# A change to a kernel

A Trainium2 kernel in raw Bass. Each change is traced through the code before it is run; then its result is given, and at the end why.

## The inputs

The reference program's inputs, by name, type and shape:

~~~text
x: float32 [1250, 512]
src: int32 [21250]
dst: int32 [21250]
edge_attr_64: float32 [21250, 64]
L0_gnn_W1: float32 [1088, 512]
L0_gnn_b1: float32 [512]
L0_gnn_W2: float32 [512, 512]
L0_gnn_b2: float32 [512]
L0_gnn_W3: float32 [1024, 512]
L0_gnn_b3: float32 [512]
L0_gnn_W4: float32 [512, 512]
L0_gnn_b4: float32 [512]
L0_gnn_gamma: float32 [512]
L0_gnn_beta: float32 [512]
L1_gnn_W_l: float32 [512, 512]
L1_gnn_b_l: float32 [512]
L1_gnn_W_r: float32 [512, 512]
L1_gnn_gamma: float32 [512]
L1_gnn_beta: float32 [512]
L2_gnn_W1: float32 [512, 512]
L2_gnn_b1: float32 [512]
L2_gnn_W2: float32 [512, 512]
L2_gnn_b2: float32 [512]
L3_gnn_W1: float32 [512, 512]
L3_gnn_b1: float32 [512]
L3_gnn_W2: float32 [512, 512]
L3_gnn_b2: float32 [512]
~~~

## The kernel

This version passes the check below. Parts that the changes do not touch are left out, as marked.

~~~python
import concourse.bass as bass
from concourse import mybir
from contextlib import ExitStack
F32 = mybir.dt.float32
F32R = mybir.dt.float32r
F16 = mybir.dt.float16
I32 = mybir.dt.int32
ACT = mybir.ActivationFunctionType
ALU = mybir.AluOpType
AX = mybir.AxisListType
P = 128
N = 1250
D = 512
KD = D // P
E = 21250
ED = 64
R = -(-N // P)
NP = R * P
LASTR = N - (R - 1) * P
TE = 4
BE = TE * P
NB = -(-E // BE)
# ... lines 23 to 27 left out
SRC_CHUNKS = [(0, 427), (427, 427), (854, NP - 854)]
# ... lines 29 to 31 left out
class Blk:
    def __init__(self, k, lead, half, it2=None, total=NB):
        self.k, self.it2, self.total = k, it2, total
        self.lead, self.half = lead, half
    def at(self, off):
        return Blk(self.k + off, self.lead, self.half, self.it2, self.total)
    def real(self):
        return self.it2 is not None or 0 <= self.k < self.total
    def count(self, per, part=None):
        return self.lead * per + (self.k * per + (per if part is None else part))
# ... lines 42 to 44 left out
    def slot(self):
        return self.k % 2
    def number(self):
        return self.k if self.it2 is None else self.it2 + self.k
FIRST_STEP, LOOP_FROM, LOOP_TO, LAST_STEP = -3, 4, NB - 5, NB + 1
assert (LOOP_TO - LOOP_FROM + 1) % 2 == 0
def steps(eng, p, body):
    lead, half = eng.snap(p * NB), eng.snap(p * (NB // 2))
# ... lines 53 to 61 left out
def cols(r, n=D):
    return bass.ds(r * n, n)
def gnn(nc, x, src, dst, eaT, w0a, w0b, w0c, b01, w02, b02, w03, b03, w04, b04, g0, be0,
        w1l, b1l, w1r, g1, be1, w21, b21, w22, b22, w31, b31, w32, b32, out):
    top = ExitStack()
    with top:
        def sb(name, shape, dt=F32, ctx=top):
            return ctx.enter_context(nc.sbuf_tensor(name, shape, dt))
        def pb(name, shape, ctx):
            return ctx.enter_context(nc.psum_tensor(name, shape, F32))
        def sem(name):
            return top.enter_context(nc.semaphore(name))
        def dram(name, shape):
            return nc.dram_tensor(name, shape, F32, kind="Internal").ap()
        p_dram = dram("p_dram", [NP, D])
        q_dram = dram("q_dram", [NP, D])
# ... lines 78 to 84 stand in the diff
        nrdeg = sb("nrdeg", [P, R])
        has = sb("has", [P, R])
        eps_col = sb("eps_col", [P, 1])
        half_pi = sb("half_pi", [P, 1])
        relT = sb("relT", [P, TE, NB])
        srcT = sb("srcT", [P, TE, NB])
        idx_all = sb("idx_all", [P, NB * 2 * TE], I32)
        base_f = sb("base_f", [1, NB])
        base_i = sb("base_i", [1, NB], I32)
# ... lines 94 to 99 stand in the diff
            src_f = sb("src_f", [NB, BE], F32, ctx)
            rel_f = sb("rel_f", [NB, BE], F32, ctx)
            dstc_f = sb("dstc_f", [NB, BE], F32, ctx)
# ... lines 103 to 107 left out
            w_raw = sb("w_raw", [P, 2 * KD, D], F32, ctx)
            w_hi = sb("w_hi", [P, 2 * KD, D], F32R, ctx)
            w_lo = sb("w_lo", [P, 2 * KD, D], F32R, ctx)
            b1_bc = sb("b1_bc", [P, D], F32, ctx)
            zeros = sb("zeros", [P, NP], F32, ctx)
# ... lines 113 to 129 left out
            with nc.Block() as block:
# ... lines 131 to 156 left out
                def _(pool):
# ... lines 158 to 160 left out
                    nc.gpsimd.affine_select(out=ident[:, :], in_=ident[:, :], compare_op=ALU.not_equal, fill=1.0, base=0,
                                            pattern=[[-1, P]], channel_multiplier=1).then_inc(ident_ready, 1)
                @block.vector
                def _(dve_):
# ... lines 165 to 201 left out
                    def bias(cnt, u, reuse):
# ... lines 203 to 220 left out
                def _(act):
# ... lines 222 to 233 left out
                    def high(cnt, u):
                        act.wait_ge(t_ready, cnt)
                        nc.scalar.copy(xT_hi[:, u, :], ps_t[u][:, :]).then_inc(hi_ready, 1)
# ... lines 237 to 261 left out
                def _(pe):
# ... lines 263 to 269 left out
                    def turn(cnt, u):
                        pe.wait_ge(xs_ready, cnt)
                        for k in range(KD):
                            last = nc.tensor.transpose(ps_t[u][:, k * P:(k + 1) * P], xs[:, u, k * P:(k + 1) * P], ident[:, :])
                        last.then_inc(t_ready, 1)
                    def products(cnt, u, reuse):
                        pe.wait_ge(lo_ready, cnt)
                        for j, (ps, ready, evac) in enumerate(((ps_p, p_ready, p_evac), (ps_q, q_ready, q_evac))):
                            if reuse is not None:
                                pe.wait_ge(evac, reuse)
                            for k in range(KD):
                                for i, (a, w) in enumerate(((xT_hi, w_hi), (xT_hi, w_lo), (xT_lo, w_hi))):
                                    last = nc.tensor.matmul(ps[:, :], a[:, u, k * P:(k + 1) * P], w[:, j * KD + k, :],
                                                            start=(k == 0 and i == 0), stop=(k == KD - 1 and i == 2))
                            last.then_inc(ready, 1)
                    turn(1, 0)
                    turn(2, 1)
                    pe.wait_ge(w_split, 2)
                    products(1, 0, None)
                    turn(3, 0)
                    products(2, 1, 1)
                    with pe.Fori(1, R // 2 - 1) as h:
                        turn(h * 2 + 2, 1)
                        products(h * 2 + 1, 0, h * 2)
                        turn(h * 2 + 3, 0)
                        products(h * 2 + 2, 1, h * 2 + 1)
                    turn(R, 1)
                    products(R - 1, 0, R - 2)
# ... lines 298 to 304 stand in the diff
        for layer, (w_x, w_m, vecs) in enumerate(layers, 1):
            if layer > 1:
                with nc.Block() as block:
# ... lines 308 to 311 left out
            mean_layer(nc, sb, pb, sem, sems, layer, ident, eps_col, X, rdeg, nrdeg, has, slow, adjT_dram, w_x, w_m, vecs, out)
def edge_phase(nc, sb, pb, sem, ident, half_pi, relT, srcT, idx_all, base_f, base_i, npass,
               p_dram, q_dram, agg_dram, adj_dram, eaT, w0c, w02, b02):
    with ExitStack() as ctx:
        w_raw = sb("e_w_raw", [P, KD, D], F32, ctx)
# ... lines 317 to 326 stand in the diff
        idx = sb("idx", [P, 2, 2 * TE], I32, ctx)
# ... lines 328 to 350 stand in the diff
        ea_in = [sem(f"edge_ea_in{i}") for i in range(2)]
        p_in = [sem(f"edge_p_in{i}") for i in range(2)]
        q_in = [sem(f"edge_q_in{i}") for i in range(2)]
        def passes(eng, body):
            n = eng.value_load(npass[0:1, 0:1], min_val=1, max_val=MAXPASS)
            with eng.Fori(0, n) as p:
                body(p)
                eng.wait_ge(summed, p * (NB * 32) + NB * 32)
                eng.sem_inc(turn, 1)
        with nc.Block() as block:
            @block.sync
            def _(sp):
# ... lines 363 to 369 stand in the diff
                        if b.at(-2).real():
                            sp.wait_ge(ea_ready, b.at(-2).count(1))
                        for half in range(2):
                            sp.dma_start(ea_raw[half * ED:(half + 1) * ED, b.slot, :],
                                         eaT[:, bass.ds(b.number() * BE, BE)]).then_inc(ea_in[b.slot], 16)
                def one_pass(p):
                    steps(sp, p, step)
                passes(sp, one_pass)
            @block.gpsimd
            def _(pool):
# ... lines 380 to 387 stand in the diff
                def step(s):
                    b = s.at(3)
                    if b.real():
                        if b.at(-2).real():
                            wait(x1_ready, b.at(-2).count(TE))
                        g.tensor_copy(idx[:, b.slot, :], idx_all[:, bass.ds(b.number() * (2 * TE), 2 * TE)]).then_inc(idx_ready, 1)
                        wait(idx_ready, b.count(1))
                        for c in range(TE):
                            g.indirect_dma_start(G[:, b.slot, c * D:(c + 1) * D], None, p_dram,
                                                 bass.IndirectOffsetOnAxis(ap=idx[:, b.slot, c:c + 1], axis=0)).then_inc(p_in[b.slot], 16)
                        wait(p_in[b.slot], b.slot_count(16 * TE))
                        for c in range(TE):
                            g.indirect_dma_start(G[:, b.slot, c * D:(c + 1) * D], None, q_dram,
                                                 bass.IndirectOffsetOnAxis(ap=idx[:, b.slot, TE + c:TE + c + 1], axis=0),
                                                 compute_op=ALU.add).then_inc(q_in[b.slot], 16)
                    b = s.at(-1)
                    if b.real():
                        for half in range(2):
# ... lines 406 to 411 left out
                            g.tensor_tensor(m_lo[:, c], m2[:, c], m_hi[:, c].bitcast(F32), ALU.subtract).then_inc(m_ready, 1)
                    b = s.at(-2)
                    if b.real():
                        if b.at(-1).real():
                            wait(summed, b.at(-1).count(32))
                        wait(adj_evac, b.count(len(SRC_CHUNKS)))
                        wait(agg_evac, b.count(1))
                        row = g.value_load(base_i[0:1, bass.ds(b.number(), 1)], min_val=0, max_val=NP)
                        g.dma_start(adj_dram[bass.ds(row, P), :], adj_sb[:, b.slot, :], accum_op=ALU.add).then_inc(summed, 16)
                        g.dma_start(agg_dram[bass.ds(row, P), :], agg_sb[:, b.slot, :], accum_op=ALU.add).then_inc(summed, 16)
                def one_pass(p):
                    wait(shifted, p + 1)
                    steps(pool, p, step)
                passes(pool, one_pass)
            def passes_dve(dve_, body):
                v = nc.vector
                n = dve_.value_load(npass[0:1, 0:1], min_val=1, max_val=MAXPASS)
                with dve_.Fori(0, n) as p:
                    body(p)
# ... lines 431 to 488 stand in the diff
                        if b.at(-2).real():
                            dve_.wait_ge(pre_ready, b.at(-2).count(TE))
                        v.tensor_copy(ea_parts[:, b.slot, :], ea_raw[:, b.slot, :]).then_inc(ea_hi, 1)
                        dve_.wait_ge(ea_hi, b.count(1))
                        v.tensor_tensor(ea_parts[ED:P, b.slot, :], ea_raw[ED:P, b.slot, :],
                                        ea_parts[ED:P, b.slot, :].bitcast(F32), ALU.subtract).then_inc(ea_ready, 1)
                dve_.sem_inc(shifted, 1)
                def one_pass(p):
                    steps(dve_, p, step)
                passes_dve(dve_, one_pass)
# ... lines 499 to 508 stand in the diff
                            act.wait_ge(summed, b.at(-2).count(32))
# ... lines 510 to 620 stand in the diff
                passes(pe, one_pass)
def row_steps(eng, first, last, lo, hi, body):
    for k in range(first, lo):
# ... lines 624 to 626 left out
    for k in range(hi + 1, last + 1):
        body(Blk(k, 0, 0, total=R))
def three_products(nc, ps, a_hi, a_lo, w_hi, w_lo, first, last):
    for k in range(KD):
        for i, (a, w) in enumerate(((a_hi, w_hi), (a_hi, w_lo), (a_lo, w_hi))):
            ins = nc.tensor.matmul(ps[:, :], a[:, k * P:(k + 1) * P], w[:, k, :], start=(first and k == 0 and i == 0),
                                   stop=(last and k == KD - 1 and i == 2))
# ... lines 634 to 640 stand in the diff
        w_hi, w_lo = sb("n0_w_hi", [P, 3 * KD, D], F32R, ctx), sb("n0_w_lo", [P, 3 * KD, D], F32R, ctx)
        b3, b4 = sb("b3", [P, D], F32, ctx), sb("b4", [P, D], F32, ctx)
# ... lines 643 to 646 left out
        adj_in, adjT_sb = sb("adj_in", [P, NP], F32, ctx), sb("adjT_sb", [P, NP], F32, ctx)
# ... lines 648 to 650 left out
        sd, rs = sb("n0_sd", [P, 1], F32, ctx), sb("n0_rs", [P, 1], F32, ctx)
        mdeg, mdeg1, gt = sb("mdeg", [P, 1], F32, ctx), sb("mdeg1", [1, 1], F32, ctx), sb("gt", [1, 1], F32, ctx)
# ... lines 653 to 658 stand in the diff
            sem("n0_" + n) for n in (
                "w_in", "c_in", "w_split", "xs_ready", "T_ready", "hi_ready", "lo_ready", "z_out", "z_ready", "sig", "atan",
                "t_ready", "a_in", "aT_ready", "aT_evac", "aT_out", "d_ready", "dve", "deg_tr", "us_ready", "u_T", "u_hi",
                "u_lo", "y_ready", "y_used", "sd_ready", "turn", "ag_in", "c_dve", "mv_ready")]
# ... lines 663 to 668 stand in the diff
                    sp.dma_start(t[:, :], bcast(b)).then_inc(c_in, 16)
                def step(s):
                    b = s.at(1)
                    if b.real():
                        if b.k > 0 or b.it2 is not None:
                            sp.wait_ge(T_ready, b.at(-1).count(1))
                        sp.dma_start(ag[:, :], agg_dram[bass.ds(b.number() * P, P), :]).then_inc(ag_in, 16)
                        if b.k > 0 or b.it2 is not None:
                            sp.wait_ge(aT_ready, b.at(-1).count(1))
                            sp.wait_ge(d_ready, b.at(-1).count(1))
                        sp.dma_start(adj_in[:, :], adj_dram[bass.ds(b.number() * P, P), :]).then_inc(a_in, 16)
                    if s.real():
                        sp.wait_ge(aT_evac, s.count(1))
                        sp.dma_start(adjT_dram[bass.ds(s.number() * P, P), :], adjT_sb[:, :]).then_inc(aT_out, 16)
                row_steps(sp, -1, R - 1, 0, R - 2, step)
                sp.wait_ge(aT_out, 16 * R)
            @block.scalar
            def _(act):
# ... lines 687 to 692 stand in the diff
                        if b.k > 0 or b.it2 is not None:
                            act.wait_ge(T_ready, b.at(-1).count(1))
                            act.sem_inc(turn, 1)
                        a.copy(xs[:, :], X[:, cols(b.number())]).then_inc(xs_ready, 1)
                    if s.real():
                        act.wait_ge(aT_ready, s.count(1))
                        if s.k > 0 or s.it2 is not None:
                            act.wait_ge(aT_out, s.at(-1).count(16))
                        a.copy(adjT_sb[:, :], ps_adj[:, :]).then_inc(aT_evac, 1)
                row_steps(act, -1, R - 1, 1, R - 2, step)
                act.wait_ge(z_ready, R)
                for h in range(2):
                    c = slice(h * (R // 2) * D, (h + 1) * (R // 2) * D)
                    a.activation(TH[:, c], Z[:, c], ACT.Sigmoid, scale=-1.0).then_inc(sig, 1)
                    act.wait_ge(sig, h + 1)
                    a.activation(TH[:, c], TH[:, c], ACT.Arctan).then_inc(atan, 1)
                for h in range(2):
                    c = slice(h * (R // 2) * D, (h + 1) * (R // 2) * D)
                    act.wait_ge(atan, h + 1)
                    a.activation(TH[:, c], TH[:, c], ACT.Sin, scale=-2.0, bias=half_pi[:, :]).then_inc(t_ready, 1)
                def step2(s):
                    act.wait_ge(u_T, s.count(1))
                    a.copy(T_hi[0][:, :], ps_T[0][:, :]).then_inc(u_hi, 1)
                    for j in range(2):
                        act.wait_ge(mv_ready, s.count(2, j + 1))
                        a.activation(sd[:, :], mv[:, 1:2], ACT.Sqrt, bias=eps_col[:, :]).then_inc(sd_ready, 1)
                row_steps(act, 0, R - 1, 0, R - 1, step2)
# ... lines 720 to 725 stand in the diff
                def z_of(b):
                    dve_.wait_ge(z_out, b.count(1))
                    v.tensor_tensor(Z[:, cols(b.number())], ps_out[:, :], b3[:, :], ALU.add).then_inc(z_ready, 1)
                def step(s):
                    if s.real():
                        dve_.wait_ge(T_ready, s.count(1))
                        for i in range(2):
                            v.tensor_copy(T_hi[i][:, :], ps_T[i][:, :]).then_inc(hi_ready, 1)
                            dve_.wait_ge(hi_ready, s.count(2, i + 1))
                            v.tensor_tensor(T_lo[i][:, :], ps_T[i][:, :], T_hi[i][:, :].bitcast(F32), ALU.subtract).then_inc(lo_ready, 1)
                        dve_.wait_ge(a_in, s.count(16))
                        dve_.sem_inc(turn, 1)
                        v.tensor_reduce(deg[:, bass.ds(s.number(), 1)], adj_in[:, :], AX.X, ALU.add).then_inc(d_ready, 1)
                    if s.k >= 1 or s.it2 is not None:
                        z_of(s.at(-1))
                row_steps(dve_, 0, R, 1, R - 1, step)
                v.wait_ge(d_ready, R)
                v.tensor_reduce(mdeg[:, :], deg[:, :], AX.X, ALU.max).then_inc(deg_tr, 1)
# ... lines 744 to 795 left out
            def _(pe):
                t = nc.tensor
                def step(s):
                    pe.wait_ge(xs_ready, s.count(1))
                    pe.wait_ge(ag_in, s.count(16))
                    for ps, src_ in ((ps_T[0], xs), (ps_T[1], ag)):
                        for k in range(KD):
                            last = t.transpose(ps[:, k * P:(k + 1) * P], src_[:, k * P:(k + 1) * P], ident[:, :])
                    last.then_inc(T_ready, 1)
                    pe.wait_ge(a_in, s.count(16))
                    if s.k > 0 or s.it2 is not None:
                        pe.wait_ge(aT_evac, s.at(-1).count(1))
                    for k in range(R):
                        last = t.transpose(ps_adj[:, k * P:(k + 1) * P], adj_in[:, k * P:(k + 1) * P], ident[:, :])
                    last.then_inc(aT_ready, 1)
                    if s.k > 0 or s.it2 is not None:
                        pe.wait_ge(z_ready, s.at(-1).count(1))
                    pe.wait_ge(lo_ready, s.count(2))
                    three_products(nc, ps_out, T_hi[0], T_lo[0], w_hi[:, 0:KD, :], w_lo[:, 0:KD, :], True, False)
                    three_products(nc, ps_out, T_hi[1], T_lo[1], w_hi[:, KD:2 * KD, :], w_lo[:, KD:2 * KD, :], False, True).then_inc(z_out, 1)
# ... lines 816 to 819 left out
                def step2(s):
                    pe.wait_ge(us_ready, s.count(1))
                    for k in range(KD):
                        last = t.transpose(ps_T[0][:, k * P:(k + 1) * P], us[:, k * P:(k + 1) * P], ident[:, :])
# ... lines 824 to 831 left out
def mean_layer(nc, sb, pb, sem, sems, layer, ident, eps_col, X, rdeg, nrdeg, has, slow, adjT_dram, w_x, w_m, vecs, out):
    n_ = f"n{layer}_"
    with ExitStack() as ctx:
# ... lines 835 to 850 left out
        if layer == 1:
# ... lines 852 to 854 left out
            mean, scale = sb("mean", [P, D], F32, ctx), sb("scale", [P, D], F32, ctx)
# ... lines 856 to 861 left out
        with nc.Block() as block:
            @block.sync
            def _(sp):
# ... lines 865 to 868 left out
                def step(s):
                    if past(s.at(-1)):
                        sp.wait_ge(m_out, s.at(-1).count(1))
                    sp.dma_start(adjT[:, :], adjT_dram[bass.ds(s.number() * P, P), :]).then_inc(a_in, 16)
# ... lines 873 to 881 left out
            def _(act):
# ... lines 883 to 889 left out
                def step(s):
                    if s.real():
                        for i in range(2):
                            if i == 0:
                                act.wait_ge(T_ready, s.count(1))
                            a.copy(T_hi[i][:, :], ps_T[i][:, :]).then_inc(hi_ready, 1)
                    b = s.at(1)
                    if b.real():
                        if past(b.at(-1)):
                            act.wait_ge(T_ready, b.at(-1).count(1))
                            act.sem_inc(turn, 1)
                        a.copy(xs[:, :], X[:, cols(b.number())]).then_inc(xs_ready, 1)
                    if layer != 1 and past(s.at(-1)):
                        deviation(s.at(-1))
# ... lines 904 to 919 left out
            def _(pool):
                if layer == 1:
# ... lines 922 to 924 left out
                    g.affine_select(out=valid[:, :], in_=ones[:, :], compare_op=ALU.is_ge, fill=0.0, base=LASTR - 1,
                                    pattern=[[0, P]], channel_multiplier=-1).then_inc(valid_ready, 1)
            @block.vector
            def _(dve_):
# ... lines 929 to 987 left out
                def step(s):
                    if s.real():
                        low(s)
                    if past(s.at(-1)) and s.at(-1).real():
                        finish(s.at(-1))
                    if s.at(1).real():
                        mean_of(s.at(1))
# ... lines 995 to 1017 left out
            def _(pe):
                t = nc.tensor
                is_slow = pe.value_load(slow[0:1, 0:1], min_val=0, max_val=1)
                def sums(b):
                    pe.wait_ge(a_in, b.count(16))
                    if past(b.at(-1)):
                        pe.wait_ge(ms_ready, b.at(-1).count(1))
                    pe.sem_inc(turn, 1)
                    with pe.If(is_slow):
                        products_of(b, F32)
                    with pe.Else():
                        products_of(b, F32R)
                def products_of(b, dt):
                    for k in range(R):
                        for i, xx in enumerate((X_hi, X_lo)):
                            last = t.matmul(ps_m[:, :], adjT[:, k * P:(k + 1) * P].bitcast(dt), xx[:, cols(k)].bitcast(dt),
                                            start=(k == 0 and i == 0), stop=(k == R - 1 and i == 1))
                    last.then_inc(m_out, 1)
                def turn_both(b):
                    pe.wait_ge(xs_ready, b.count(1))
                    pe.wait_ge(ms_ready, b.count(1))
                    for ps, src_ in ((ps_T[0], xs), (ps_T[1], ms)):
                        for k in range(KD):
                            last = t.transpose(ps[:, k * P:(k + 1) * P], src_[:, k * P:(k + 1) * P], ident[:, :])
# ... lines 1042 to 1048 left out
                def step(s):
                    if s.real():
                        turn_both(s)
                    if s.at(1).real():
                        sums(s.at(1))
                    if s.real():
                        products(s)
# ... lines 1056 to 1098 left out
~~~

## The check

Each version is built for the chip and then run in the instruction-level simulator with its race detector on. The run must end, and the outputs must be finite and agree with the reference within bounds. A version can fail by a data race, a semaphore race, a deadlock, NaN or inf, wrong values, a read of memory that it has not written, or a refusal by the build. The simulator fills memory that was never written with NaN and refuses most reads of bytes that still belong to an earlier tile. The race detector takes semaphore waits and drains, with what follows from them, as order. Queue order serves between TensorE's matmuls and transposes, except in the row-tile case below; on another engine it does not order a compute instruction's write after an earlier compute instruction's read, whatever the distance. It also counts as data races, when nothing orders them, two engines on one PSUM bank and 32-partition quadrant, reads included; two matmuls from different row tiles of one tiling mode into one bank and quadrant; and two Pool instructions in which different Q7 cores both read or both write the same 16 partitions, the cores being counted from each operand's start partition. A wait on an engine's compute instruction covers its earlier compute instructions. Most reads of SBUF or PSUM bytes last written under another tensor's name are refused, padding included.

## Change 1, to the kernel above

~~~diff
--- before.py
+++ after.py
@@ -78,7 +78,6 @@
         agg_dram = dram("agg_dram", [DROWS, D])
         adj_dram = dram("adj_dram", [DROWS, NP])
         adjT_dram = dram("adjT_dram", [R * P, NP])
-        X = sb("X", [P, R * D])
         ident = sb("ident", [P, P])
         deg = sb("deg", [P, R])
         rdeg = sb("rdeg", [P, R])
@@ -94,6 +93,7 @@
         npass = sb("npass", [1, 1], I32)
         slow = sb("slow", [1, 1], I32)
         with ExitStack() as ctx:
+            X = sb("X0", [P, R * D], F32, ctx)
             dst_i = sb("dst_i", [NB, BE], I32, ctx)
             src_i = sb("src_i", [NB, BE], I32, ctx)
             dst_f = sb("dst_f", [NB, BE], F32, ctx)
@@ -298,7 +298,8 @@
                     products(R, 1, R - 1)
         edge_phase(nc, sb, pb, sem, ident, half_pi, relT, srcT, idx_all, base_f, base_i, npass,
                    p_dram, q_dram, agg_dram, adj_dram, eaT, w0c, w02, b02)
-        first_layer(nc, sb, pb, sem, ident, half_pi, eps_col, X, deg, rdeg, nrdeg, has, slow, agg_dram,
+        X = sb("X", [P, R * D])
+        first_layer(nc, sb, pb, sem, ident, half_pi, eps_col, X, x, deg, rdeg, nrdeg, has, slow, agg_dram,
                     adj_dram, adjT_dram, w03, b03, w04, b04, g0, be0)
         sems = [sem("mean_" + n) for n in MEAN_SEMS]
         layers = ((w1r, w1l, [b1l, g1, be1]), (w21, w22, [b21, b22]), (w31, w32, [b31, b32]))
@@ -317,10 +318,7 @@
         w2_hi, w2_lo = sb("w2_hi", [P, KD, D], F32R, ctx), sb("w2_lo", [P, KD, D], F32R, ctx)
         wc_raw = sb("wc_raw", [P, D], F32, ctx)
         wc_hi, wc_lo = sb("wc_hi", [P, D], F32R, ctx), sb("wc_lo", [P, D], F32R, ctx)
-        b2_raw, b2_t = sb("b2_raw", [2, D], F32, ctx), sb("b2_t", [2, D], F32, ctx)
-        b2_hi, b2_parts = sb("b2_hi", [2, D], F32R, ctx), sb("b2_parts", [2, D], F32R, ctx)
-        part, part_sign = sb("part", [2, 1], F32, ctx), sb("part_sign", [2, 1], F32, ctx)
-        ones2 = sb("ones2", [2, P], F32R, ctx)
+        b2 = sb("b2", [P, D], F32, ctx)
         iota_src = sb("iota_src", [P, NP], F16, ctx)
         ea_raw = sb("ea_raw", [P, 2, BE], F32, ctx)
         ea_parts = sb("ea_parts", [P, 2, BE], F32R, ctx)
@@ -328,23 +326,23 @@
         G = sb("G", [P, 2, TE * D], F32, ctx)
         x1 = sb("x1", [P, 2, TE * D], F32, ctx)
         h1 = sb("h1", [P, 2, TE * D], F32, ctx)
-        hT_hi = sb("hT_hi", [P, TE, D], F32R, ctx)
-        hT_lo = sb("hT_lo", [P, TE, D], F32R, ctx)
+        hT_hi = sb("hT_hi", [P, 2, D], F32R, ctx)
+        hT_lo = sb("hT_lo", [P, 2, D], F32R, ctx)
+        x2 = sb("x2", [P, 2, TE * D], F32, ctx)
         m2 = sb("m2", [P, TE * D], F32, ctx)
         m_hi, m_lo = sb("m_hi", [P, TE * D], F32R, ctx), sb("m_lo", [P, TE * D], F32R, ctx)
-        oh_src = sb("oh_src", [P, TE, NP], F16, ctx)
-        oh_win = sb("oh_win", [P, TE, P], F16, ctx)
-        oh_winr = sb("oh_winr", [P, TE, P], F32R, ctx)
+        oh_src = sb("oh_src", [P, 2, TE, NP], F16, ctx)
+        oh_win = sb("oh_win", [P, 2, TE, P], F16, ctx)
+        oh_winr = sb("oh_winr", [P, 2, TE, P], F32R, ctx)
         agg_sb = sb("agg_sb", [P, 2, D], F32, ctx)
         adj_sb = sb("adj_sb", [P, 2, NP], F32, ctx)
-        ps_x2 = pb("ps_x2", [P, TE * D], ctx)
-        ps_pre, ps_tr = pb("ps_pre", [P, D], ctx), pb("ps_tr", [P, D], ctx)
+        ps_pre, ps_tr, ps_x2 = ([pb(f"{n}{i}", [P, D], ctx) for i in range(2)] for n in ("ps_pre", "ps_tr", "ps_x2"))
         ps_adj, ps_agg = pb("ps_adj", [P, D], ctx), pb("ps_agg", [P, D], ctx)
-        (w_in, iota_ready, pool_const, w_split, dve, pre_ready, x1_ready, sig1, atan1, t1_ready, h1_ready, tr_ready,
+        (w_in, iota_ready, x2_evac, w_split, dve, pre_ready, x1_ready, sig1, atan1, t1_ready, h1_ready, tr_ready,
          hi_ready, hT_ready, x2_ready, sig2, atan2, t2_ready, m2_ready, mhi_ready, m_ready, oh_ready, adj_ready,
          adj_evac, agg_ready, agg_evac, summed, ea_hi, ea_ready, idx_ready, shifted, turn) = [
             sem("edge_" + n) for n in (
-                "w_in", "iota_ready", "pool_const", "w_split", "dve", "pre_ready", "x1_ready", "sig1", "atan1", "t1_ready",
+                "w_in", "iota_ready", "x2_evac", "w_split", "dve", "pre_ready", "x1_ready", "sig1", "atan1", "t1_ready",
                 "h1_ready", "tr_ready", "hi_ready", "hT_ready", "x2_ready", "sig2", "atan2", "t2_ready", "m2_ready",
                 "mhi_ready", "m_ready", "oh_ready", "adj_ready", "adj_evac", "agg_ready", "agg_evac", "summed",
                 "ea_hi", "ea_ready", "idx_ready", "shifted", "turn")]
@@ -363,7 +361,7 @@
                 sp.dma_start(w_raw[:, :, :], w02.rearrange("(k p) d -> p k d", p=P)).then_inc(w_in, 16)
                 for half in range(2):
                     sp.dma_start(wc_raw[half * ED:(half + 1) * ED, :], w0c).then_inc(w_in, 16)
-                    sp.dma_start(b2_raw[half:half + 1, :], b02.rearrange("(a d) -> a d", a=1)).then_inc(w_in, 16)
+                sp.dma_start(b2[:, :], bcast(b02)).then_inc(w_in, 16)
                 def step(s):
                     b = s.at(3)
                     if b.real():
@@ -380,8 +378,6 @@
                 g = nc.gpsimd
                 g.iota(iota_src[:, :], pattern=[[1, NP]], base=0, channel_multiplier=0,
                        allow_small_or_imprecise_dtypes=True).then_inc(iota_ready, 1)
-                g.iota(part[:, :], pattern=[[0, 1]], base=0, channel_multiplier=1,
-                       allow_small_or_imprecise_dtypes=True).then_inc(pool_const, 1)
                 def wait(s, v):
                     pool.wait_ge(s, v)
                     pool.sem_inc(turn, 1)
@@ -431,58 +427,53 @@
                     dve_.wait_ge(summed, p * (NB * 32) + NB * 32)
                     v.tensor_scalar(relT[:, :, :], relT[:, :, :], float(P), None, ALU.subtract)
                     v.tensor_scalar(base_f[:, :], base_f[:, :], float(P), float(NP), ALU.add, ALU.min).then_inc(dve, 1)
-                    dve_.wait_ge(dve, p + 2)
+                    dve_.wait_ge(dve, p + 1)
                     v.tensor_copy(base_i[:, :], base_f[:, :]).then_inc(shifted, 1)
             @block.vector
             def _(dve_):
                 v = nc.vector
-                v.memset(ones2[:, :].bitcast(F32), 1.0)
-                dve_.wait_ge(w_in, 16 * 5)
-                dve_.wait_ge(w_split, 3)
+                dve_.wait_ge(w_in, 16 * 4)
+                dve_.wait_ge(w_split, 2)
                 v.tensor_tensor(w2_lo[:, :, :], w_raw[:, :, :], w2_hi[:, :, :].bitcast(F32), ALU.subtract)
-                v.tensor_tensor(wc_lo[:, :], wc_raw[:, :], wc_hi[:, :].bitcast(F32), ALU.subtract)
-                dve_.wait_ge(pool_const, 1)
-                v.tensor_scalar(part_sign[:, :], part[:, :], -2.0, 1.0, ALU.mult, ALU.add)
-                v.tensor_scalar(b2_t[:, :], b2_raw[:, :], part[:, 0:1], None, ALU.mult).then_inc(dve, 1)
-                dve_.wait_ge(dve, 1)
-                v.scalar_tensor_tensor(b2_parts[:, :], b2_hi[:, :].bitcast(F32), part_sign[:, 0:1], b2_t[:, :],
-                                       ALU.mult, ALU.add).then_inc(w_split, 1)
+                v.tensor_tensor(wc_lo[:, :], wc_raw[:, :], wc_hi[:, :].bitcast(F32), ALU.subtract).then_inc(w_split, 1)
                 dve_.wait_ge(iota_ready, 1)
-                def one_hots(b):
+                def step(s):
                     for c in range(TE):
-                        i = b.number()
-                        v.tensor_scalar(oh_src[:, c, :], iota_src[:, :], srcT[:, c, bass.ds(i, 1)], None, ALU.is_equal)
-                        v.tensor_scalar(oh_win[:, c, :], iota_src[:, 0:P], relT[:, c, bass.ds(i, 1)], None, ALU.is_equal)
-                        last = v.tensor_scalar(oh_winr[:, c, :], iota_src[:, 0:P], relT[:, c, bass.ds(i, 1)], None, ALU.is_equal)
-                    last.then_inc(oh_ready, 1)
-                def step(s):
-                    for c in range(TE):
+                        b, e = (s, c - 1) if c > 0 else (s.at(-1), TE - 1)
+                        if b.real():
+                            dve_.wait_ge(x2_ready, b.count(TE, e + 1))
+                            v.tensor_tensor(x2[:, b.slot, cols(e)], ps_x2[e % 2][:, :], b2[:, :], ALU.add).then_inc(x2_evac, 1)
                         b = s.at(2)
                         if b.real():
                             if c == 0:
                                 dve_.wait_ge(q_in[b.slot], b.slot_count(16 * TE))
                             dve_.wait_ge(pre_ready, b.count(TE, c + 1))
-                            v.tensor_tensor(x1[:, b.slot, cols(c)], ps_pre[:, :], G[:, b.slot, cols(c)], ALU.add).then_inc(x1_ready, 1)
-                        if s.real():
-                            dve_.wait_ge(tr_ready, s.count(TE, c + 1))
-                            v.tensor_copy(hT_hi[:, c, :], ps_tr[:, :]).then_inc(hi_ready, 1)
-                            dve_.wait_ge(hi_ready, s.count(TE, c + 1))
-                            v.tensor_tensor(hT_lo[:, c, :], ps_tr[:, :], hT_hi[:, c, :].bitcast(F32), ALU.subtract).then_inc(hT_ready, 1)
-                    b = s.at(-1)
-                    if b.real():
-                        for c in range(TE):
-                            if c % 2 == 0:
-                                dve_.wait_ge(t2_ready, b.count(2, c // 2 + 1))
-                            v.tensor_tensor(m2[:, cols(c)], ps_x2[:, cols(c)], m2[:, cols(c)], ALU.mult).then_inc(m2_ready, 1)
-                        if b.at(-1).real():
-                            dve_.wait_ge(agg_ready, b.at(-1).count(1))
-                        one_hots(b)
-                    b = s.at(1)
-                    if b.real():
-                        dve_.wait_ge(t1_ready, b.count(1))
-                        for c in range(TE):
-                            v.tensor_tensor(h1[:, b.slot, cols(c)], x1[:, b.slot, cols(c)], h1[:, b.slot, cols(c)],
-                                            ALU.mult).then_inc(h1_ready, 1)
+                            v.tensor_tensor(x1[:, b.slot, cols(c)], ps_pre[c % 2][:, :], G[:, b.slot, cols(c)], ALU.add).then_inc(x1_ready, 1)
+                        b, e = (s, c + 1) if c < TE - 1 else (s.at(1), 0)
+                        if b.real():
+                            dve_.wait_ge(hi_ready, b.count(TE, e + 1))
+                            v.tensor_tensor(hT_lo[:, e % 2, :], ps_tr[e % 2][:, :], hT_hi[:, e % 2, :].bitcast(F32), ALU.subtract).then_inc(hT_ready, 1)
+                        b = s.at(-1)
+                        if b.real():
+                            if c == 0 and b.at(-2).real():
+                                dve_.wait_ge(adj_ready, b.at(-2).count(len(SRC_CHUNKS)))
+                                dve_.sem_inc(turn, 1)
+                            i = bass.ds(b.number(), 1)
+                            v.tensor_scalar(oh_src[:, b.slot, c, :], iota_src[:, :], srcT[:, c, i], None, ALU.is_equal)
+                            v.tensor_scalar(oh_win[:, b.slot, c, :], iota_src[:, 0:P], relT[:, c, i], None, ALU.is_equal)
+                            v.tensor_scalar(oh_winr[:, b.slot, c, :], iota_src[:, 0:P], relT[:, c, i], None, ALU.is_equal).then_inc(oh_ready, 1)
+                        b = s.at(-1)
+                        if b.real() and c in (1, 2):
+                            dve_.wait_ge(t2_ready, b.count(2, c))
+                            for e in (2 * c - 2, 2 * c - 1):
+                                v.tensor_tensor(m2[:, cols(e)], x2[:, b.slot, cols(e)], m2[:, cols(e)], ALU.mult).then_inc(m2_ready, 1)
+                        b = s.at(1)
+                        if b.real() and c == 2:
+                            for e in range(TE):
+                                if e % 2 == 0:
+                                    dve_.wait_ge(t1_ready, b.count(2, e // 2 + 1))
+                                v.tensor_tensor(h1[:, b.slot, cols(e)], x1[:, b.slot, cols(e)], h1[:, b.slot, cols(e)],
+                                                ALU.mult).then_inc(h1_ready, 1)
                     b = s.at(3)
                     if b.real():
                         dve_.wait_ge(ea_in[b.slot], b.slot_count(32))
@@ -499,10 +490,9 @@
             @block.scalar
             def _(act):
                 a = nc.scalar
-                act.wait_ge(w_in, 16 * 5)
+                act.wait_ge(w_in, 16 * 4)
                 a.copy(w2_hi[:, :, :], w_raw[:, :, :]).then_inc(w_split, 1)
                 a.copy(wc_hi[:, :], wc_raw[:, :]).then_inc(w_split, 1)
-                a.copy(b2_hi[:, :], b2_raw[:, :]).then_inc(w_split, 1)
                 def evac_adj(b, j):
                     if b.real():
                         if j == 0 and b.at(-2).real():
@@ -510,111 +500,122 @@
                         o, n = SRC_CHUNKS[j]
                         act.wait_ge(adj_ready, b.count(len(SRC_CHUNKS), j + 1))
                         a.copy(adj_sb[:, b.slot, o:o + n], ps_adj[:, 0:n]).then_inc(adj_evac, 1)
+                def evac_agg(b):
+                    if b.real():
+                        if b.at(-2).real():
+                            act.wait_ge(summed, b.at(-2).count(32))
+                        act.wait_ge(agg_ready, b.count(1))
+                        a.copy(agg_sb[:, b.slot, :], ps_agg[:, :]).then_inc(agg_evac, 1)
+                def high(b, e):
+                    if b.real():
+                        act.wait_ge(tr_ready, b.count(TE, e + 1))
+                        a.copy(hT_hi[:, e % 2, :], ps_tr[e % 2][:, :]).then_inc(hi_ready, 1)
+                def arctan(b, half, x_, ready, free, t_, sig, atan):
+                    if b.real():
+                        c = slice(half * 2 * D, (half + 1) * 2 * D)
+                        act.wait_ge(ready, b.count(TE, 2 * half + 2))
+                        free(b, half)
+                        a.activation(t_(b)[:, c], x_[:, b.slot, c], ACT.Sigmoid, scale=-1.0).then_inc(sig, 1)
+                        act.wait_ge(sig, b.count(2, half + 1))
+                        a.activation(t_(b)[:, c], t_(b)[:, c], ACT.Arctan).then_inc(atan, 1)
+                def sine(b, half, t_, atan, ready):
+                    if b.real():
+                        c = slice(half * 2 * D, (half + 1) * 2 * D)
+                        act.wait_ge(atan, b.count(2, half + 1))
+                        a.activation(t_(b)[:, c], t_(b)[:, c], ACT.Sin, scale=-2.0, bias=half_pi[:, :]).then_inc(ready, 1)
+                def h1_free(b, half):
+                    if b.at(-2).real():
+                        act.wait_ge(tr_ready, b.at(-2).count(TE))
+                def m2_free(b, half):
+                    if b.at(-1).real():
+                        act.wait_ge(m_ready, b.at(-1).count(2, half + 1))
+                def arctan1(b, half):
+                    arctan(b, half, x1, x1_ready, h1_free, lambda b: h1[:, b.slot, :], sig1, atan1)
                 def arctan2(b, half):
-                    if b.real():
-                        c = slice(half * 2 * D, (half + 1) * 2 * D)
-                        act.wait_ge(x2_ready, b.count(TE, 2 * half + 2))
-                        if b.at(-1).real():
-                            act.wait_ge(m_ready, b.at(-1).count(2, half + 1))
-                        a.activation(m2[:, c], ps_x2[:, c], ACT.Sigmoid, scale=-1.0).then_inc(sig2, 1)
-                        act.wait_ge(sig2, b.count(2, half + 1))
-                        a.activation(m2[:, c], m2[:, c], ACT.Arctan).then_inc(atan2, 1)
-                def step(s):
-                    m = s.at(-2)
-                    evac_adj(m, 0)
+                    arctan(b, half, x2, x2_evac, m2_free, lambda b: m2, sig2, atan2)
+                def sine1(b, half):
+                    sine(b, half, lambda b: h1[:, b.slot, :], atan1, t1_ready)
+                def sine2(b, half):
+                    sine(b, half, lambda b: m2, atan2, t2_ready)
+                def step(s):
                     arctan2(s.at(-1), 1)
-                    evac_adj(m, 1)
-                    b = s.at(-1)
-                    if b.real():
-                        for half in range(2):
-                            c = slice(half * 2 * D, (half + 1) * 2 * D)
-                            act.wait_ge(atan2, b.count(2, half + 1))
-                            a.activation(m2[:, c], m2[:, c], ACT.Sin, scale=-2.0, bias=half_pi[:, :]).then_inc(t2_ready, 1)
-                    evac_adj(m, 2)
-                    if m.real():
-                        act.wait_ge(agg_ready, m.count(1))
-                        a.copy(agg_sb[:, m.slot, :], ps_agg[:, :]).then_inc(agg_evac, 1)
-                    b = s.at(1)
-                    if b.real():
-                        act.wait_ge(atan1, b.count(1))
-                        a.activation(h1[:, b.slot, :], h1[:, b.slot, :], ACT.Sin, scale=-2.0, bias=half_pi[:, :]).then_inc(t1_ready, 1)
-                    b = s.at(2)
-                    if b.real():
-                        act.wait_ge(x1_ready, b.count(TE))
-                        if b.at(-2).real():
-                            act.wait_ge(tr_ready, b.at(-2).count(TE))
-                        a.activation(h1[:, b.slot, :], x1[:, b.slot, :], ACT.Sigmoid, scale=-1.0).then_inc(sig1, 1)
-                        act.wait_ge(sig1, b.count(1))
-                        a.activation(h1[:, b.slot, :], h1[:, b.slot, :], ACT.Arctan).then_inc(atan1, 1)
+                    evac_agg(s.at(-2))
+                    high(s, 1)
+                    sine2(s.at(-1), 0)
+                    sine2(s.at(-1), 1)
+                    evac_adj(s.at(-2), 0)
+                    high(s, 2)
+                    sine1(s.at(1), 0)
+                    sine1(s.at(1), 1)
+                    evac_adj(s.at(-2), 1)
+                    high(s, 3)
+                    arctan1(s.at(2), 0)
                     arctan2(s, 0)
+                    evac_adj(s.at(-2), 2)
+                    high(s.at(1), 0)
+                    arctan1(s.at(2), 1)
                 def one_pass(p):
                     steps(act, p, step)
                 passes(act, one_pass)
             @block.tensor
             def _(pe):
                 t = nc.tensor
-                pe.wait_ge(w_split, 4)
+                pe.wait_ge(w_split, 3)
+                def bank_free(sem, b, c):
+                    if c >= 2:
+                        pe.wait_ge(sem, b.count(TE, c - 1))
+                    elif b.at(-1).real():
+                        pe.wait_ge(sem, b.at(-1).count(TE, c + 3))
                 def rest_of_first(b, c):
                     if c == 0:
                         pe.wait_ge(ea_ready, b.count(1))
-                    if c > 0:
-                        pe.wait_ge(x1_ready, b.count(TE, c))
-                    elif b.at(-1).real():
-                        pe.wait_ge(x1_ready, b.at(-1).count(TE))
+                    bank_free(x1_ready, b, c)
                     for i, w in enumerate((wc_hi, wc_lo)):
-                        last = t.matmul(ps_pre[:, :], ea_parts[:, b.slot, c * P:(c + 1) * P], w[:, :], start=(i == 0), stop=(i == 1))
+                        last = t.matmul(ps_pre[c % 2][:, :], ea_parts[:, b.slot, c * P:(c + 1) * P], w[:, :], start=(i == 0), stop=(i == 1))
                     last.then_inc(pre_ready, 1)
                 def adjacency(b, j):
-                    n_ = len(SRC_CHUNKS)
-                    if j == 0:
-                        pe.wait_ge(oh_ready, b.count(1))
+                    chunks = len(SRC_CHUNKS)
                     if j > 0:
-                        pe.wait_ge(adj_evac, b.count(n_, j))
+                        pe.wait_ge(adj_evac, b.count(chunks, j))
                     elif b.at(-1).real():
-                        pe.wait_ge(adj_evac, b.at(-1).count(n_))
+                        pe.wait_ge(adj_evac, b.at(-1).count(chunks))
                     o, n = SRC_CHUNKS[j]
                     for k in range(TE):
-                        last = t.matmul(ps_adj[:, 0:n], oh_win[:, k, :], oh_src[:, k, o:o + n], start=(k == 0), stop=(k == TE - 1))
+                        last = t.matmul(ps_adj[:, 0:n], oh_win[:, b.slot, k, :], oh_src[:, b.slot, k, o:o + n], start=(k == 0), stop=(k == TE - 1))
                     last.then_inc(adj_ready, 1)
                 def sums(b):
+                    pe.wait_ge(oh_ready, b.count(TE))
                     pe.wait_ge(m_ready, b.count(2))
                     if b.at(-1).real():
                         pe.wait_ge(agg_evac, b.at(-1).count(1))
                     for k in range(TE):
                         for i, m in enumerate((m_hi, m_lo)):
-                            last = t.matmul(ps_agg[:, :], oh_winr[:, k, :], m[:, cols(k)], start=(k == 0 and i == 0),
+                            last = t.matmul(ps_agg[:, :], oh_winr[:, b.slot, k, :], m[:, cols(k)], start=(k == 0 and i == 0),
                                             stop=(k == TE - 1 and i == 1))
                     last.then_inc(agg_ready, 1)
                 def turn_h(b, c):
                     pe.wait_ge(h1_ready, b.count(TE, c + 1))
-                    if c > 0:
-                        pe.wait_ge(hT_ready, b.count(TE, c))
-                    elif b.at(-1).real():
-                        pe.wait_ge(hT_ready, b.at(-1).count(TE))
+                    bank_free(hT_ready, b, c)
                     for k in range(KD):
-                        last = t.transpose(ps_tr[:, k * P:(k + 1) * P], h1[:, b.slot, c * D + k * P:c * D + (k + 1) * P], ident[:, :])
+                        last = t.transpose(ps_tr[c % 2][:, k * P:(k + 1) * P], h1[:, b.slot, c * D + k * P:c * D + (k + 1) * P], ident[:, :])
                     last.then_inc(tr_ready, 1)
                 def second(b, c):
                     pe.wait_ge(hT_ready, b.count(TE, c + 1))
-                    if b.at(-1).real():
-                        pe.wait_ge(m2_ready, b.at(-1).count(TE, c + 1))
-                    for k in range(KD):
-                        for i, (h, w) in enumerate(((hT_hi, w2_hi), (hT_hi, w2_lo), (hT_lo, w2_hi))):
-                            t.matmul(ps_x2[:, cols(c)], h[:, c, k * P:(k + 1) * P], w[:, k, :], start=(k == 0 and i == 0), stop=False)
-                    t.matmul(ps_x2[:, cols(c)], ones2[:, :], b2_parts[:, :], start=False, stop=True).then_inc(x2_ready, 1)
+                    bank_free(x2_evac, b, c)
+                    three_products(nc, ps_x2[c % 2], hT_hi[:, c % 2, :], hT_lo[:, c % 2, :], w2_hi, w2_lo, True, True).then_inc(x2_ready, 1)
                 def step(s):
                     for c in range(TE):
                         if s.at(2).real():
                             rest_of_first(s.at(2), c)
                         if s.at(-2).real():
-                            if c < len(SRC_CHUNKS):
-                                adjacency(s.at(-2), c)
+                            if c == 0:
+                                sums(s.at(-2))
                             else:
-                                sums(s.at(-2))
+                                adjacency(s.at(-2), c - 1)
+                        b = s if c < TE - 1 else s.at(1)
+                        if b.real():
+                            turn_h(b, (c + 1) % TE)
                         if s.real():
-                            turn_h(s, c)
-                    if s.real():
-                        for c in range(TE):
                             second(s, c)
                 def one_pass(p):
                     steps(pe, p, step)
@@ -634,7 +635,7 @@
     return ins
 def bcast(vec):
     return vec.rearrange("(a d) -> a d", a=1).to_broadcast([P, D])
-def first_layer(nc, sb, pb, sem, ident, half_pi, eps_col, X, deg, rdeg, nrdeg, has, slow, agg_dram,
+def first_layer(nc, sb, pb, sem, ident, half_pi, eps_col, X, x, deg, rdeg, nrdeg, has, slow, agg_dram,
                 adj_dram, adjT_dram, w03, b03, w04, b04, g0, be0):
     with ExitStack() as ctx:
         w_raw = sb("n0_w_raw", [P, 3 * KD, D], F32, ctx)
@@ -653,6 +654,7 @@
         ps_T = [pb(f"n0_ps_T{i}", [P, D], ctx) for i in range(2)]
         ps_adj = pb("n0_ps_adj", [P, NP], ctx)
         ps_out, ps_deg = pb("n0_ps_out", [P, D], ctx), pb("n0_ps_deg", [1, P], ctx)
+        x_in = sem("n0_x_in")
         (w_in, c_in, w_split, xs_ready, T_ready, hi_ready, lo_ready, z_out, z_ready, sig, atan, t_ready, a_in, aT_ready,
          aT_evac, aT_out, d_ready, dve, deg_tr, us_ready, u_T, u_hi, u_lo, y_ready, y_used, sd_ready, turn, ag_in,
          c_dve, mv_ready) = [
@@ -663,6 +665,9 @@
         with nc.Block() as block:
             @block.sync
             def _(sp):
+                sp.wait_ge(x_in, 1)
+                sp.dma_start(X[:, 0:(R - 1) * D].rearrange("p (r d) -> p r d", d=D), x[0:(R - 1) * P, :].rearrange("(r p) d -> p r d", p=P)).then_inc(x_in, 16)
+                sp.dma_start(X[0:LASTR, (R - 1) * D:], x[(R - 1) * P:N, :]).then_inc(x_in, 16)
                 sp.dma_start(w_raw[:, 0:2 * KD, :], w03.rearrange("(k p) d -> p k d", p=P)).then_inc(w_in, 16)
                 sp.dma_start(w_raw[:, 2 * KD:, :], w04.rearrange("(k p) d -> p k d", p=P)).then_inc(w_in, 16)
                 for t, b in ((b3, b03), (b4, b04), (gam, g0), (bet, be0)):
@@ -687,6 +692,7 @@
                 a = nc.scalar
                 act.wait_ge(w_in, 32)
                 a.copy(w_hi[:, :, :], w_raw[:, :, :]).then_inc(w_split, 1)
+                act.wait_ge(x_in, 33)
                 def step(s):
                     b = s.at(1)
                     if b.real():
@@ -720,6 +726,7 @@
             @block.vector
             def _(dve_):
                 v = nc.vector
+                v.memset(X[:, (R - 1) * D:], 0.0).then_inc(x_in, 1)
                 dve_.wait_ge(w_split, 1)
                 v.tensor_tensor(w_lo[:, :, :], w_raw[:, :, :], w_hi[:, :, :].bitcast(F32), ALU.subtract).then_inc(w_split, 1)
                 dve_.wait_ge(c_in, 64)
~~~

### Trace

1. Hunks in order.
- X becomes `X0` in the first ExitStack. A new `X` is allocated after `edge_phase`, and `x` is passed to `first_layer`.
- The bias parts (`ones2`, `part`, `b2_parts`) go, and `b2` [128, 512] comes in.
- hT_hi and hT_lo shrink to two slots. `x2` is new. `oh_src`, `oh_win` and `oh_winr` get two slots.
- PSUM becomes ps_pre, ps_tr and ps_x2 at two banks each, plus ps_adj and ps_agg.
- `pool_const` gives way to `x2_evac`. w_in is now 4 DMAs, w_split totals 3, and the dve wait is p + 1.
- The DVE, ACT and PE step bodies are reordered.
- `first_layer` gets `x_in`, a memset, two loads and a wait for 33.

2. Space. PSUM is 2+2+2+1+1 = 8 banks of 2 KiB, exactly all of them. Edge SBUF per partition:
- w_raw with w2_hi/lo is 24576, the wc trio 6144, b2 2048, iota 2560, ea 8192, idx 64.
- G, x1 and h1 are 49152, hT 8192, x2 16384, m2/m_hi/m_lo 24576.
- The one-hots are 20480+2048+4096, agg_sb 4096, adj_sb 10240.

The sum is 182848, plus about 3.7 KB of persistent tensors. That is about 182 KiB against roughly 208 usable. It fits.

3. Setup counts. DMAs: w02, two w0c halves, b2, so 64 = `16 * 4`. ACT increments w_split to 1 and 2. DVE waits for 2, and its `wc_lo` subtraction makes 3. PE waits for 3. The w2_lo write precedes wc_lo on DVE and is covered by it. b2 is read by DVE after its w_in wait. With the old setup increment of `dve` gone, pass p makes p+1, matching `dve_.wait_ge(dve, p + 1)`. That wait also covers the relT update before the next pass reads it.

4. Are the two-bank counts right? `bank_free` for c=0 waits `b.at(-1).count(TE, 3)`, which is chunk 2 in bank 0. For c=1 it is part 4, chunk 3 in bank 1. For c=2 it is part 1, chunk 0, and for c=3 part 2, chunk 1. Each names the previous user of bank c % 2. For ps_tr the freeing event is hT_ready. It follows hi_ready, so both the ACT and the DVE reader are finished. ps_pre frees on x1_ready and ps_x2 on x2_evac. ACT and DVE never read one ps_tr bank together, since DVE first waits `hi_ready` of that chunk.

5. Is hT overwritten while TensorE still reads it? `high(b, e)` writes slot e % 2 after tr_ready(e). On PE, iteration c issues turn_h(c+1), then second(c). So turn_h(s,2) follows second(s,0), turn_h(s+1,0) in iteration 3 follows second(s,2), and turn_h(s,1) follows second(s-1,3). The Trainium skill says matmuls complete in program order, so tr_ready implies the old reader is done. The old DVE read of hT_hi is covered by PE's hT_ready wait inside turn_h.

6. Does DVE overwrite x2 behind its own earlier read? x2(s) shares a slot with x2(s-2), read by the m2 product in step s-1 at c=1,2. Queue order is not enough. The first write of x2(s) waits x2_ready(s,1). PE's second(s,0) comes after `sums(s-2)`, which waits `m_ready` of s-2, and that comes after Pool consumed m2_ready. The sigmoid's read is covered by t2_ready. The slot is clean for s=2 (sums(0) is real) and later.

7. Does x1(s+2) overwrite x1(s) under the h1 product of step s-1? PE has waited for h1_ready(s,1) when it does rest_of_first(s+2,0). DVE then writes only chunk 0. Chunk 1 needs pre_ready 2, issued after turn_h(s,1) waited for h1_ready(s,2). Chunks 2 and 3 follow the same pattern. ACT's reads of x1(s) come before t1_ready(s), hence before h1_ready. Each chunk is ordered.

8. h1 and m2. Sigmoid into h1(s+2) waits `tr_ready` of s at 4, after every product and transpose. Sigmoid into m2 waits m_ready(b-1, half+1). The Pool lines ahead of m_lo are left out, and their waits are not guessed. The m2 product for c=1 takes chunks 0,1 after t2_ready part 1, and c=2 takes 2,3 after part 2. x2 chunk 3 was evacuated at c=0 of that step.

9. One-hots. DVE step s writes block s-1 in the slot of s-3 after adj_ready(s-3, all three). On PE sums(s-3) comes first and the three adjacency groups later, so the last adj_ready covers both uses. Readers wait `oh_ready` count(TE). The adjacency calls sit behind sums on the same queue.

10. Deadlock, a middle step s.
- ACT begins with arctan2(s-1,1), needing x2_evac(s-1,4). DVE does that first at c=0, from second(s-1,3) of the earlier step.
- ACT evac_agg(s-2) needs sums, in PE's c=0. high(s,1) needs turn(s,1), also c=0. DVE then makes hT_lo(s,1), and PE goes on to second(s,1).
- evac_adj(s-2,0) needs PE c=1, high(s,2) the same. sine1(s+1) needs only ACT's own earlier arctans. The h1 product at DVE c=2 gets t1_ready before turn(s+1,0).
- arctan2(s,0) needs x2_evac(s,2), first at DVE c=2, and m_ready(s-1,1), from m2 chunks of DVE c=1.
- high(s+1,0) needs PE's last turn, which needs h1_ready(s+1,1). DVE c=3 then makes hT_lo(s+1,0). arctan1(s+2,1) needs x1_ready 4, ahead of that on DVE.

No cycle shows.

11. Ends. At s=-2 only x1(0) and its sigmoids run. At s=-1, c=2 gives h1(0), c=3 turn_h(0,0) and hT_lo(0,0). At s=42, x2(41,3), m2(41) and oh(41) are made, and at s=43 sums(41) and the evacuations. The loop from 4 to 37 has all offsets real. Every engine waits for `summed` between passes, which everything feeds.

12. Sums. agg_sb is reused after summed(b-2) at 32, before the copy. Pool serializes the two DMAs per block, so that count is unambiguous.

13. `first_layer`. DVE's memset of X columns 4608 to 5119 gives x_in 1. SP waits 1 and loads 9 row blocks, then 98 rows. The total is 1+32 = 33, which ACT awaits before any xs copy. All 128×5120 words are written under the name X, padding 98..127 by the memset. A wait of 33 needs all three increments, and the wait of 1 precedes the DMAs' issue. One concern remains: the Trainium skill advises a dedicated DMA semaphore that is 0 at first DMA use, and here it is 1. The printed lines show no count going wrong, but a refusal by a checker is not excluded. The left-out DVE lines that use X come behind T_ready as far as the printed steps show.

14. Operands. `x2` adds one PSUM and one SBUF tensor. three_products gets [128,512] views and w2 tiles in F32R. All are legal.

15. Weighing. No fault was followed to a failure. The x1(s+2) write over the slot just read by the h1 product is closed chunk by chunk by `pe.wait_ge(h1_ready, b.count(TE, c + 1))` ahead of the next rest_of_first. Remaining doubts are the mixed `x_in` semaphore and the unseen Pool waits. The forecast is a pass.

Verdict before the run: it passes the check (chance of passing: 80 in 100).

### Result

The version passed the check.

## Why change 1 passed

A near version deadlocked:

~~~text
DeadlockException: Deadlock detected!
simulate(): machine quiescent with 6 timeline(s) still parked — deadlock:
  Core 0: DVE waits for an instruction of its own.
  The program has branches, so an instruction said to be still to come may never run.
  Core 0: DVE is stuck at I-2489 (TensorCopy, kernel.py:431): edge_dve (Sem129) is 1 and must be >= 2. DVE I-2485 (TensorScalarPtr, kernel.py:429) adds 1 on each pass of its loop, and DVE is stuck in that loop at I-2489.
[cut]
~~~

From that version to this one:

~~~diff
--- before.py
+++ after.py
@@ -428,5 +428,5 @@
                     v.tensor_scalar(relT[:, :, :], relT[:, :, :], float(P), None, ALU.subtract)
                     v.tensor_scalar(base_f[:, :], base_f[:, :], float(P), float(NP), ALU.add, ALU.min).then_inc(dve, 1)
-                    dve_.wait_ge(dve, p + 2)
+                    dve_.wait_ge(dve, p + 1)
                     v.tensor_copy(base_i[:, :], base_f[:, :]).then_inc(shifted, 1)
             @block.vector
~~~

The closest call is the count behind `dve`. The change deletes the setup block whose `b2_t` line ended in `.then_inc(dve, 1)`. In the printed code the only increment left is the one on the `base_f` update, once per pass. After pass p the semaphore holds p + 1, and `dve_.wait_ge(dve, p + 1)` asks for exactly that. The wait also keeps `base_i` behind the `base_f` write on the same engine.

The near version differs only in keeping `p + 2`. Its message says `edge_dve` "is 1 and must be >= 2", with DVE stuck at the TensorCopy inside its own loop. That is p = 0: one increment, and the next lies behind the stuck copy. In the kernel before the change, the setup increment supplied the missing one.

The rule comes from the code and the message: a wait must be reachable from increments that do not lie behind it.

The other new risks close in print. `bank_free` names the previous user of bank `c % 2`. Each x1 chunk is rewritten only after PE's `h1_ready` wait for that chunk. `x_in` reaches 33 only when the memset and both loads have finished. The x2 rewrite closes in print too: DVE's first write of x2(s) waits `x2_ready`, PE's `second(s,0)` before it waits `hT_ready` for chunk 0 of block s, and DVE makes that chunk at c=3 of step s-1, after the m2 products that read x2(s-2).

The trace in hindsight. The forecast was right. Step 3 decided the near version's point, with the right count p + 1; steps 4 to 9 close the buffer reuse.

Step 11 is false in "only x1(0) and its sigmoids run": at s = -2, `s.at(3)` is block 1, so its loads, gathers and `ea_parts` split run too, and so do block 0's arctans. Step 12 is false in "Pool serializes the two DMAs per block": no wait stands between the two. The wait on `b.at(-1).count(32)` serializes blocks, which is why multiples of 32 are unambiguous.

Steps 6 and 8 lean on left-out Pool lines, and step 13 on left-out DVE lines. Step 6 had no need to: the printed `hT_ready` wait in `second` already orders the x2 rewrite. The pass settles step 13's `x_in` doubt for the check, not for the chip.

To carry over. When a change deletes a setup instruction that increments a semaphore, recount each later wait on it, at p = 0 first, especially where the next increment lies behind that wait in the same loop.
